# A change to a kernel

A Trainium2 kernel in raw Bass. Each change is traced through the code before it is run; then its result is given, and at the end why.

## The inputs

From the reference program:

~~~python
kernel_name = 'mk_gnn_ffn_d1_gnn_r8_d37eb0'
~~~

The reference program's inputs, by name, type and shape:

~~~text
x: float32 [6250, 256]
src: int32 [100000]
dst: int32 [100000]
L0_gnn_W1: float32 [512, 256]
L0_gnn_g1: float32 [512]
L0_gnn_b1: float32 [512]
L0_gnn_W2: float32 [256, 512]
L0_gnn_g2: float32 [256]
L0_gnn_b2: float32 [256]
L0_ffn_W1: float32 [256, 1024]
L0_ffn_b1: float32 [1024]
L0_ffn_Wg: float32 [1024, 8]
L0_ffn_bg: float32 [8]
L0_ffn_Wd: float32 [8, 1024, 256]
L0_ffn_bd: float32 [8, 256]
~~~

## The kernel

This version passes the check below. Parts that the changes do not touch are left out, as marked.

~~~python
from contextlib import ExitStack
import concourse.bass as bass
from concourse import mybir
F32, F16, I32, F32R = mybir.dt.float32, mybir.dt.float16, mybir.dt.int32, mybir.dt.float32r
I16, U8 = mybir.dt.int16, mybir.dt.uint8
ACT = mybir.ActivationFunctionType
ALU = mybir.AluOpType
AX = mybir.AxisListType
P = 128
N, C, IC, HID, NEXP, NE = 6250, 256, 512, 1024, 8, 100000
EPS = 1e-5
NT = -(-N // P)
NP_ = NT * P
LAST = N - (NT - 1) * P
KC, KI, KH = C // P, IC // P, HID // P
# ... lines 16 to 59 left out
def gnn_ffn_kernel(nc, x, src, dst, w1t, g1, b1, w2t, g2, b2, fw1, fb1, fwg, fbg, fwd, fbd, out, upto=99):
    with ExitStack() as ctx:
# ... lines 62 to 80 left out
        m.at = at
# ... lines 82 to 99 left out
        take = Place(m, R5)
# ... lines 101 to 106 left out
        m.id16 = small("id16", [P], F16)
# ... lines 108 to 143 left out
        m.ps = ctx.enter_context(nc.psum_tensor("ps", [P, 8, 512], F32))
# ... lines 145 to 148 left out
        m.xn_dram = nc.dram_tensor("xn_dram", [NP_, 2 * C], F16, kind="Internal").ap()
        m.w1_dram = nc.dram_tensor("w1_dram", [W1ITEMS, P, 2 * 512], F16, kind="Internal").ap()
        m.wd_dram = nc.dram_tensor("wd_dram", [WDITEMS, P, 2 * 512], F16, kind="Internal").ap()
# ... lines 152 to 154 left out
        m.sorted_h = nc.dram_tensor("sorted_h", [NEXP * REG + P, HID], F32, kind="Internal").ap()
# ... lines 156 to 172 left out
        m.gw = gate_weights(m)
# ... lines 174 to 196 left out
        last = dve.scalar_tensor_tensor(y, t, 1.5, y, ALU.add, ALU.mult)
# ... lines 198 to 202 left out
def prepare(nc, m, a):
# ... lines 204 to 212 left out
    at = lambda name, off, shape, dt: m.at(name, off, shape, dt)
# ... lines 214 to 218 left out
    take = Place(m, m.r3 + 37632)
# ... lines 220 to 224 left out
    take = Place(m, m.work)
# ... lines 226 to 228 left out
    tri, ones16, hist = take("tri", [P, P], F16), take("ones16", [P, P], F16), take("hist", [P, NT], F16)
# ... lines 230 to 243 left out
    S = m.short_sem
    s_pad, s_dst, s_src, s_low, s_words, s_packed, s_rows, s_kept = (S("a_" + n) for n in ("pad", "dst", "src", "low", "words", "packed", "rows", "kept"))
    s_const, s_oh, s_hist, s_histS, s_cnt, s_nrow = (S("a_" + n) for n in ("const", "oh", "hist", "histS", "cnt", "nrow"))
# ... lines 247 to 260 left out
    def sync(sp):
# ... lines 262 to 277 left out
        with nc.allow_non_contiguous_dma("batch norm's parameters to partitions"):
            for to, par in ((m.bn_g1, a.g1), (m.bn_b1, a.b1), (m.bn_g2, a.g2), (m.bn_b2, a.b2)):
                sp.dma_start(to[:, :], par.rearrange("(f p) -> p f", p=P)).then_inc(s_par, 16)
# ... lines 281 to 318 left out
    def gpsimd(pool):
        pool.iota(m.iota_r[:, :], [[1, P]], base=0, channel_multiplier=0, allow_small_or_imprecise_dtypes=True).then_inc(s_const, 1)
        pool.iota(m.iota_k[:, :], [[1, KEYS + 1]], base=0, channel_multiplier=0, allow_small_or_imprecise_dtypes=True).then_inc(s_const, 1)
        pool.memset(tri[:, :], 1.0).then_inc(s_const, 1)
# ... lines 323 to 377 left out
    def tensor(pe):
        pe.wait_ge(s_oh, 3)
# ... lines 380 to 386 left out
        pe.matmul(m.ps[:, 5, 0:NT], tri[:, :], hist[:, :], start=False, stop=True).then_inc(s_cnt, 1)
# ... lines 388 to 427 left out
    def vector(dve):
        link = chain_on(m, dve)
# ... lines 430 to 442 left out
        dve.scalar_tensor_tensor(half_words[:, :, 0], src_i[:, :], 2.0, low_i[:, :], ALU.mult, ALU.subtract).then_inc(s_words, 1)
        dve.wait_ge(s_const, 2)
        wide = lambda k, n: head_f[:, k, :].unsqueeze(2).to_broadcast([HP, NH, n])
        dve.tensor_tensor(oh_l[:, :, :], wide(0, P), m.iota_r[:HP, :].unsqueeze(1).to_broadcast([HP, NH, P]), ALU.is_equal).then_inc(s_oh, 1)
        high = m.iota_k[:HP, 0:NT].unsqueeze(1).to_broadcast([HP, NH, NT])
        dve.tensor_tensor(oh_h[:, :, :], wide(1, NT), high, ALU.is_equal).then_inc(s_oh, 1)
        dve.tensor_tensor(below[:, :, :], wide(1, NT), high, ALU.is_lt).then_inc(s_oh, 1)
# ... lines 450 to 506 left out
        dve.sem_inc(s_first, 1)
# ... lines 508 to 519 left out
        dve.sem_inc(s_col, 1)
# ... lines 521 to 525 left out
        for i in range(NT):
            if i == LISTS:
# ... lines 528 to 531 left out
                dve.sem_inc(s_lsp, 1)
# ... lines 533 to 536 left out
            dve.scalar_tensor_tensor(m.table1[:, i, C:], m.x[:, i, :], scale[:, i:i + 1], m.table1[:, i, :C],
                                     ALU.mult, ALU.subtract).then_inc(s_lo, 1)
# ... lines 539 to 547 left out
def store_table(sp, m, table, t0, t1, s_out):
    sp.dma_start(m.table_dram[t0 * P:t1 * P, :].rearrange("(t p) c -> p t c", p=P), table[:, t0:t1, :]).then_inc(s_out, 16)
# ... lines 550 to 564 left out
    order, at, extra = [], [], list(range(NBUILT, NG))
# ... lines 566 to 587 left out
def aggregate_tensors(m):
    a = Names()
    take = Place(m, m.work)
# ... lines 591 to 593 left out
    take = Place(m, x_at)
# ... lines 595 to 599 left out
    a.at, a.at_i, a.blk_i = take("x_at", [P, 1], F32), take("x_at_i", [1, 1], I32), take("x_blk_i", [1, 1], I32)
# ... lines 601 to 609 left out
    S = m.sem
    a.s_oh, a.s_build, a.s_adj = S("agg_oh"), S("agg_build"), S("agg_adj")
# ... lines 612 to 621 left out
def convert(m, a, args):
# ... lines 623 to 633 left out
    def load(sp, n):
# ... lines 635 to 640 left out
        if what == "abs":
            k, q = divmod(i, NEXP // 2)
            from_, to = args.fwd[2 * q:2 * q + 2, k * P:(k + 1) * P, :].rearrange("e p c -> p e c"), raw(n).rearrange("p (e c) -> p e c", c=C)
        elif what == "x":
            if i < XITEMS - 1:
                from_, to = args.x[2 * i * P:2 * (i + 1) * P, :].rearrange("(t p) c -> p t c", p=P), raw(n).rearrange("p (t c) -> p t c", c=C)
            else:
                sp.wait_ge(a.s_zero, 2)
                from_, to = args.x[(NT - 1) * P:N, :], raw(n)[:LAST, 0:C]
        elif what == "w1":
            k, half = divmod(i, 2)
            from_, to = args.fw1[k * P:(k + 1) * P, half * 512:(half + 1) * 512], raw(n)
        else:
            e, k = divmod(i, KH // 2)
            from_, to = args.fwd[e, 2 * k * P:2 * (k + 1) * P, :].rearrange("(t p) c -> p t c", p=P), raw(n).rearrange("p (t c) -> p t c", c=C)
        sp.dma_start(to, from_).then_inc(a.s_raw[n % RAWR], 16)
    def store(sp, n):
# ... lines 658 to 661 left out
        if what == "x":
            k = min(2, NT - 2 * i)
            to = m.xn_dram[2 * i * P:(2 * i + k) * P, :].rearrange("(t p) c -> p t c", p=P)
            from_ = parts(n)[:, 0:512 * k].rearrange("p (t c) -> p t c", c=512)
        else:
            to, from_ = (m.w1_dram if what == "w1" else m.wd_dram)[i, :, :], parts(n)
        sp.dma_start(to, from_).then_inc(a.s_put[(n - NABS) % PARTR], 16)
# ... lines 669 to 697 left out
    def low(dve, n):
# ... lines 699 to 713 left out
        if what == "x" and i == XITEMS - 1 - RAWR:
# ... lines 715 to 719 left out
            dve.sem_inc(a.s_cvlo, 1)
# ... lines 721 to 725 left out
def one_hots(dve, m, n):
# ... lines 727 to 734 left out
        last = dve.tensor_scalar(a.oh_k[:, n % OHR, i, :], m.iota_k[:, :], m.keyrem[:, 0, j, w:w + 1], None, ALU.is_equal)
    last.then_inc(a.s_oh, 1)
def build_group(pe, m, n):
    a, g = m.agg, n % GPB
    pe.wait_ge(a.s_oh, n + 1)
    if n >= 3:
        pe.wait_ge(a.s_adj, n - 2)
    at = 0
    for i in range(2):
        keys = window(2 * g + i)[2] * NT
        last = pe.matmul(m.ps[:, n % 3, at:at + keys], a.oh_r[:, n % OHR, i, :], a.oh_k[:, n % OHR, i, 0:keys],
                         start=True, stop=True)
# ... lines 747 to 758 left out
def self_loops(dve, m, q, piece):
    a = m.agg
    d0, d1, last = PIECES[piece]
    dve.wait_ge(a.s_adj, GPB * q + last + 1)
    diag = m.adj[:, q % 3, d0:d1, ORDER[q]]
    dve.tensor_tensor(diag, diag, m.id16[:, d0:d1], ALU.add).then_inc(a.s_loop, 1)
# ... lines 765 to 773 left out
def aggregate(nc, m, args, second, table, agg, dis, lead=None):
# ... lines 775 to 793 left out
    def again(eng, before, each, after=None):
# ... lines 795 to 806 left out
    def gather_one_hots(dve, n):
        if bat0 + n >= GOR:
            dve.wait_ge(a.s_gused, bat0 + n - GOR + 1)
        g, part = divmod(n, PT)
# ... lines 811 to 861 left out
    def v_again(dve):
        def before():
            def link(ins):
                ins.then_inc(a.x_init, 1)
                before.n += 1
                dve.wait_ge(a.x_init, before.n)
# ... lines 868 to 875 left out
            link(dve.tensor_tensor(a.cnt[:, :], m.bstart[:, 1:NT + 1], m.bstart[:, 0:NT], ALU.subtract))
# ... lines 877 to 881 left out
            for k in range(6):
                of, to, by = a.end[:, k % 2, :], a.end[:, 1 - k % 2, :], 1 << k
                dve.tensor_copy(to[:, 0:by], of[:, 0:by]).then_inc(a.x_end, 1)
                link(dve.tensor_tensor(to[:, by:NT], of[:, by:NT], of[:, 0:NT - by], ALU.add))
                dve.wait_ge(a.x_end, 6 * second + k + 1)
            link(dve.tensor_tensor(a.first[:, :], a.end[:, 0, :], a.cnt[:, :], ALU.subtract))
            link(dve.scalar_tensor_tensor(a.first[:, :], a.first[:, :], -float(XT * P), m.bstart[:, 0:NT], ALU.mult, ALU.add))
            link(dve.tensor_copy(a.sel[:, :], a.first[:, :]))
        def each(it):
            def link(ins, n):
                ins.then_inc(a.x_chain, 1)
                dve.wait_ge(a.x_chain, it * CHAIN + n)
# ... lines 894 to 903 left out
            link(dve.tensor_scalar(a.idl[:, :], m.id16[:, :], a.own[:, 0:1], None, ALU.mult), 11)
# ... lines 905 to 909 left out
            dve.sem_inc(a.x_at, 1)
            b = dve.value_load(a.blk_i[0:1, 0:1], min_val=0, max_val=NT - 1)
            dve.wait_ge(a.x_idx, it * 32 + 32)
            link(dve.tensor_scalar(a.loc[:, :], a.dst[:, :], a.base[:, 0:1], None, ALU.subtract), 17)
# ... lines 914 to 919 left out
            dve.sem_inc(a.x_tmp, 1)
# ... lines 921 to 928 left out
    def gather_batch(pe, n):
        g, part = divmod(n, PT)
        acc = m.ps[:, 5 + g % 2, :]
        if part == 0:
            if gb0 + g >= 2:
                pe.wait_ge(a.s_gev, gb0 + g - 1)
            pe.matmul(acc, m.id16[:, :], table[:, g, :], start=True, stop=False)
# ... lines 936 to 941 left out
    def turn_dense(pe, b):
        pe.wait_ge(a.s_dev, blk0 + b + 1)
        done = gb0 + sum(len(finished(i)) for i in range(b))
# ... lines 945 to 957 left out
    def t_main(pe):
        for i in range(nd + 1):
# ... lines 960 to 971 left out
            for c in range(NT):
# ... lines 973 to 985 left out
                if i < nd:
                    last = pe.matmul(acc, adj[:, :, c], table[:, c, :], start=c == 0, stop=c == NT - 1)
# ... lines 988 to 991 left out
    def t_again(pe):
        def each(it):
            pe.wait_ge(a.x_at, it + 1)
            pe.sem_inc(a.x_seen, 1)
# ... lines 996 to 998 left out
            pe.matmul(m.ps[:, 3, :], a.idl[:, :], table[:, bass.ds(b, 1), :].rearrange("p a c -> p (a c)"), start=True, stop=False)
# ... lines 1000 to 1038 left out
    def p_main(pool):
# ... lines 1040 to 1042 left out
        for n in range(nbat):
            g, part = divmod(n, PT)
# ... lines 1045 to 1050 left out
    def p_again(pool):
        def each(it):
            pool.wait_ge(a.x_idx, it * 32 + 32)
            pool.sem_inc(a.x_seen, 1)
# ... lines 1055 to 1087 left out
    def s_again(sp):
        def each(it):
            sp.wait_ge(a.x_at, it + 1)
            sp.sem_inc(a.x_seen, 1)
            at = sp.value_load(a.at_i[0:1, 0:1], min_val=0, max_val=NE)
            for to, pad in ((a.src, m.src_pad), (a.dst, m.dst_pad)):
                sp.dma_start(to[:, :], pad[bass.ds(at, XT * P)].rearrange("(p j) -> p j", j=XT)).then_inc(a.x_idx, 16)
# ... lines 1095 to 1126 left out
    def link(ins):
        m.chained += 1
        ins.then_inc(m.s_chain, 1)
        dve.wait_ge(m.s_chain, m.chained)
    return link
def linear(nc, m, a):
    take = Place(m, m.work)
# ... lines 1134 to 1140 left out
    take = Place(m, m.r4)
# ... lines 1142 to 1145 left out
    S = m.middle_sem
# ... lines 1147 to 1175 left out
    with nc.Block(no_gpsimd_drain=True) as block:
# ... lines 1177 to 1187 left out
        def _(pool):
# ... lines 1189 to 1192 left out
            pool.tensor_tensor(w2_lo[:, :, :], raw2[:, :, :], w2_hi[:, :, :].bitcast(F32), ALU.subtract).then_inc(s_w2lo, 1)
# ... lines 1194 to 1197 left out
            pool.tensor_tensor(rs[:, :], ve[:, :], mh[:, :], ALU.pow).then_inc(s_rs, 1)
# ... lines 1199 to 1207 left out
        def _(dve):
# ... lines 1209 to 1211 left out
            def w_low(q):
                f0, f1 = HALVES[q]
                dve.wait_ge(s_whi, q + 1)
                dve.tensor_tensor(w_lo[:, :, f0:f1], raw[:, :, f0:f1], w_hi[:, :, f0:f1].bitcast(F32), ALU.subtract).then_inc(s_wlo, 1)
            def low(s, par):
                dve.wait_ge(s_uhi, s + 1)
                dve.tensor_tensor(u_lo[:, par, :, :], m.agg1[:, :, cols1(s)], u_hi[:, par, :, :].bitcast(F32),
                                  ALU.subtract).then_inc(s_ulo, 1)
# ... lines 1220 to 1224 left out
            def step1(s, par, n):
                if n is None or n + 1 < NSB:
                    low(s + 1, 1 - par)
# ... lines 1228 to 1246 left out
            dve.tensor_tensor(m.aff_b1[:, :], m.bn_b1[:, :], tmp[:, :], ALU.subtract).then_inc(s_aff, 1)
# ... lines 1248 to 1253 left out
            dve.sem_inc(s_tlo, 4)
            def split(i, q, n):
# ... lines 1256 to 1258 left out
                dve.tensor_tensor(four(h_lo, q), h_all[:, :, :, bass.ds(i * P, P)], four(h_hi, q).bitcast(F32), ALU.subtract).then_inc(s_split, 1)
            def table_low(i, bank):
                dve.wait_ge(s_thi, i + 1)
                dve.scalar_tensor_tensor(m.table2[:, bass.ds(i, 1), C:].rearrange("p a c -> p (a c)"), m.ps[:, bank, 0:C],
                                         m.dis2[:, bass.ds(i, 1)], m.table2[:, bass.ds(i, 1), :C].rearrange("p a c -> p (a c)"),
                                         ALU.mult, ALU.subtract).then_inc(s_tlo, 1)
# ... lines 1265 to 1273 left out
        def _(act):
            act.sem_inc(s_h, 4)
# ... lines 1276 to 1279 left out
            def high(s, par):
                act.wait_ge(s_mm, 2 * s + 2)
                act.activation(u_hi[:, par, :, :], m.agg1[:, :, cols1(s)], ACT.Copy).then_inc(s_uhi, 1)
            def evacuate(s, par):
                for q in range(2):
                    act.wait_ge(s_mm, 2 * s + (q + 1 + 4))
                    act.activation(h_of[q][:, :, cols1(s)], m.ps[:, 4 * par + 2 * q:4 * par + 2 * q + 2, 0:SB], ACT.Copy).then_inc(s_h, 1)
            def step1(s, par, n):
                if n is None or n + 1 < NSB:
                    high(s + 1, 1 - par)
# ... lines 1290 to 1292 left out
                if n is None or n >= 1:
                    evacuate(s - 1, 1 - par)
# ... lines 1295 to 1304 left out
            def table_high(i, bank):
                act.wait_ge(s_mm2, i + (1 + 2))
                act.activation(m.table2[:, bass.ds(i, 1), :C].rearrange("p a c -> p (a c)"), m.ps[:, bank, 0:C], ACT.Copy,
# ... lines 1308 to 1321 left out
        def _(pe):
            pe.sem_inc(s_mm, 4)
            pe.wait_ge(s_wlo, 1)
            def step1(s, par, n):
                pe.wait_ge(s_ulo, s + 1)
                for q in range(2):
# ... lines 1328 to 1330 left out
                    for f in (2 * q, 2 * q + 1):
                        for t, (w, u) in enumerate(((w_hi, u_hi), (w_lo, u_hi), (w_hi, u_lo))):
                            for k in range(KC):
                                last = pe.matmul(m.ps[:, 4 * par + f, 0:SB], w[:, k, f * P:(f + 1) * P], u[:, par, k, :],
# ... lines 1335 to 1345 left out
            pe.sem_inc(s_mm2, 2)
# ... lines 1347 to 1356 left out
def finish_gnn(nc, m, a):
# ... lines 1358 to 1360 left out
    xnr = m.at("xn_ring", m.ring_at + RT * C * 4, [P, RT, 2 * C], F16)
    take = Place(m, m.work)
# ... lines 1363 to 1367 left out
    S = m.sem
    s_ve, s_mh, s_rs, s_aff, s_v, s_sum = (S("g_" + n) for n in ("ve", "mh", "rs", "aff", "v", "sum"))
    s_h, s_x1, s_ve3, s_rs3, s_shift3, s_wg = (S("g_" + n) for n in ("h", "x1", "ve3", "rs3", "shift3", "wg"))
# ... lines 1371 to 1374 left out
    gw = m.gw
    m.s_normed = S("g_normed")
    assert take.next <= m.work + 6144
    def sync(sp):
# ... lines 1379 to 1388 left out
        for q in range(len(groups) - RG):
            sp.wait_ge(s_x1, done[q])
            load(q + RG)
            if q == 3:
                sp.dma_start(gw.wg_raw[:, :, :], a.fwg.rearrange("(k p) e -> p k e", p=P)).then_inc(gw.s_par, 16)
                sp.dma_start(gw.bg[:, :], bass.AP(a.fbg.tensor, 0, [[0, P], [1, NEXP]])).then_inc(gw.s_par, 16)
        sp.dma_start(m.w1[:, :, :, :].rearrange("p n h c -> p n (h c)"), m.w1_dram.rearrange("n p f -> p n f")).then_inc(gw.s_w1, 16)
        sp.wait_ge(s_h, len(pairs))
    def gpsimd(pool, beside):
# ... lines 1398 to 1400 left out
        pool.tensor_tensor(rs2[:, :], ve2[:, :], mh[:, :KC], ALU.pow).then_inc(s_rs, 1)
        for q, (t0, k) in enumerate(groups):
            t = slice(t0, t0 + k)
            pool.wait_ge(s_ve3, q + 1)
            pool.tensor_tensor(rs3[:, t], ve3[:, t], mh[:, t], ALU.pow).then_inc(s_rs3, 1)
            if q in beside:
                beside[q]()
    def vector(dve, beside):
        link = chain_on(m, dve)
# ... lines 1410 to 1413 left out
        dve.scalar_tensor_tensor(ve2[:, :], e2[:, 0:1].to_broadcast([P, KC]), EPS, mv2[:, :, 1], ALU.mult, ALU.add).then_inc(s_ve, 1)
# ... lines 1415 to 1417 left out
        dve.tensor_tensor(b2[:, :], m.bn_b2[:, :], tmp[:, :], ALU.subtract).then_inc(s_aff, 1)
# ... lines 1419 to 1426 left out
        def stats(g):
# ... lines 1428 to 1430 left out
            for i in range(t0, t0 + k):
                dve.bn_stats(st3[:, i, :], m.rows[:, i, 0:C]).then_inc(s_sum, 1)
            if t0 + k == sum(groups[q]):
                first, n = groups[q]
                t = slice(first, first + n)
                dve.wait_ge(s_sum, first + n)
                for i in range(first, first + n):
                    last = dve.bn_aggr(mv3[:, i, :], st3[:, i, :])
                link(last)
                dve.tensor_scalar(ve3[:, t], mv3[:, t, 1], XSCALE ** -2, EPS * XSCALE ** -2, ALU.mult, ALU.add).then_inc(s_ve3, 1)
# ... lines 1441 to 1448 stand in the diff
            dve.wait_ge(s_rs3, q + 1)
            dve.scalar_tensor_tensor(shift3[:, t], mv3[:, t, 0], -1.0, rs3[:, t], ALU.mult, ALU.mult).then_inc(s_shift3, 1)
        for g in range(len(pairs) + 1):
            if g < len(pairs):
# ... lines 1453 to 1487 left out
    def tensor(pe, beside):
        for g, (t0, k) in enumerate(pairs):
# ... lines 1490 to 1495 left out
            for i in range(k):
                acc = m.ps[:, g % 4, i * C:(i + 1) * C]
                for n in range(2):
                    pe.matmul(acc, m.id16[:, :], xnr[:, (t0 + i) % RT, n * C:(n + 1) * C], start=n == 0, stop=False)
                for h in range(KC):
                    last = pe.matmul(acc[:, h * P:(h + 1) * P], m.agg2[:, h, (t0 + i) * P:(t0 + i + 1) * P], m.id32[:, :],
                                     start=False, stop=h == KC - 1)
# ... lines 1503 to 1509 stand in the diff
    lead.sync, lead.gpsimd, lead.vector, lead.scalar, lead.tensor = sync, gpsimd, vector, scalar, tensor
    return lead
def ffn_bounds(m, a):
    raw = m.at("w1f_abs", m.r1 + 20480, [P, KC, HID], F32)
    take = Place(m, m.r1 + 28672)
    wg_abs, babs = take("wg_abs", [P, KH, NEXP], F32), take("babs", [P, KH], F32)
    S = m.short_sem
    s_w1, s_b1, s_wabs, s_bp = (S("h_" + n) for n in ("w1", "b1", "wabs", "bp"))
    def on_sync(nc, sp):
        sp.dma_start(raw[:, :, :], a.fw1.rearrange("(k p) h -> p k h", p=P)).then_inc(s_w1, 16)
        with nc.allow_non_contiguous_dma("the bias of the hidden units to partitions"):
# ... lines 1521 to 1529 left out
        link = chain_on(m, dve)
# ... lines 1531 to 1541 left out
def ffn_powers(m):
# ... lines 1543 to 1552 left out
    def on_vector(dve, stage):
        link = chain_on(m, dve)
# ... lines 1555 to 1572 left out
        else:
# ... lines 1574 to 1579 left out
            inverse(inv[:, :], m.alpha[:, :])
            link(dve.tensor_scalar(m.beta[:, :], inv[:, :], low[:, 0:1], None, ALU.mult))
            dve.sem_inc(m.s_powers, 1)
    return turn, spread, on_vector
def ffn(nc, m, a, lead):
    m.wd = m.at("wd", m.wd_at, [P, NEXP, KH // 2, 2, 2, C], F16)
    gate(nc, m, a, lead)
QT, HFR, HRING = 4, 4, 6
UB = 3
LATER = 3
POOL_HIGH = (3,)
ACT_TURNED = (1, 3, 5, 7)
REG = 6400
MAXT = 56
assert MAXT * P >= N + NEXP * (P - 1) - P + 1 and REG >= NP_ + P
RW = C + 4
NQ = -(-NT // QT)
NPAIR = -(-NT // 2)
CHUNKS = NQ * KH
# ... lines 1599 to 1605 stand in the diff
    return g
def gate(nc, m, a, lead):
    rows = m.rows
    wg, bg = m.gw.wg, m.gw.bg
    take = Place(m, m.gw.next)
# ... lines 1611 to 1616 stand in the diff
    oh, ohf = take("oh", [P, 2, QT, NEXP], F16), take("ohf", [P, 2, QT, NEXP], F32)
    rk, slotf, slot = take("rk", [P, QT, NEXP], F32), take("slotf", [P, QT], F32), take("slot", [P, NT], I32)
    valid, aside = take("valid", [P, 1], F32), take("aside", [P, 1], F32)
    prow = take("prow", [P, RW], F32)
    tv, count_i, count = take("tv", [64, 1], F32), take("count_i", [64, NEXP], I32), take("count", [64, NEXP], F32)
    sums = take("sums", [64, 2, 4 + NEXP], F32)
    limit, after, mine = take("limit", [64, NEXP], F32), take("after", [64, NEXP], F32), take("mine", [64, NEXP], F32)
    before, most, table = take("before", [64, 1], F32), take("most", [64, 1], F32), take("table", [64, 2], F32)
# ... lines 1625 to 1629 left out
    take = Place(m, m.ff_at + 8192)
    xt_hi, xt_lo = take("q_xt_hi", [P, 2, KC, QT * P], F16), take("q_xt_lo", [P, 2, KC, QT * P], F16)
    hf = take("q_hf", [P, HFR, QT * P], F32)
    h_hi, h_lo = take("q_h16_hi", [P, HRING, QT * P], F16), take("q_h16_lo", [P, HRING, QT * P], F16)
    turned = [take(f"turned{n}", [P, QT, 4, KH, 32], F32) for n in range(2)]
    assert take.next <= m.r5 + 9120
    turned.append(m.at("turned2", m.rows_at, [P, QT, 4, KH, 32], F32))
    LENT = 16
    part_of = lambda i: (i >= 4) + (i >= 6)
    in_part = lambda k: sum(min(QT, NT - QT * i) for i in range(NQ) if part_of(i) == k)
    assert LENT * RW * 4 >= 4 * QT * HID
    buffer_of = [0, 1, 0, 1, 0, 2, 1, 0, 2, 1, 0, 2, 1]
    S = m.sem
    s_tr, s_xthi, s_xt, s_up, s_gelu, s_ahigh, s_phigh, s_low, s_mix = (S("q_" + n) for n in (
        "tr", "xthi", "xt", "up", "gelu", "ahigh", "phigh", "low", "mix"))
# ... lines 1645 to 1660 stand in the diff
                      prow[:, 0:C].unsqueeze(1).to_broadcast([P, HID // C, C])).then_inc(s_padded, 16)
        eng.dma_start(m.sorted_rows[at, :], prow[:, :]).then_inc(s_padded, 16)
    def pair_cols(p):
# ... lines 1664 to 1675 stand in the diff
            eng.wait_ge(s_hscat[buffer_of[i]], 16 * QT * len(held))
        elif buffer_of[i] == 2:
            eng.wait_ge(s_scat[0], 16 * LENT)
    def turned_views(c):
# ... lines 1680 to 1686 stand in the diff
        def _(sp):
            lead.sync(sp)
            sp.wait_ge(s_const, 8)
            for e in range(NEXP + 1):
                blank(sp, slice(e * REG, e * REG + P))
# ... lines 1692 to 1698 left out
            for n in range(3):
                sp.wait_ge(s_hscat[n], 16 * sum(tiles(i) for i in range(NQ) if buffer_of[i] == n))
# ... lines 1701 to 1703 left out
        def _(pool):
            pool.iota(rows[:, :, C].bitcast(I32), [[P, NT]], base=0, channel_multiplier=1).then_inc(s_const, 1)
            pool.memset(tri[:, :], 1.0).then_inc(s_init, 1)
            pool.memset(prow[:, :], 0.0).then_inc(s_init, 1)
            pool.memset(valid[:, :], 1.0).then_inc(s_init, 1)
            pool.memset(sums[:, :, :], 0.0).then_inc(s_init, 1)
            pool.wait_ge(s_init, 4)
            pool.affine_select(out=tri[:, :], in_=tri[:, :], compare_op=ALU.is_ge, fill=0.0,
# ... lines 1712 to 1716 left out
            for t in (run, m.reg_base):
# ... lines 1718 to 1727 left out
            def high(c):
                i, h = divmod(c, KH)
                wide = tiles(i) * P
                pool.wait_ge(s_gelu, c + 1)
                if c >= HRING:
                    pool.wait_ge(s_mix, c - HRING + 1)
                pool.tensor_scalar(h_hi[:, c % HRING, 0:wide], hf[:, c % HFR, 0:wide], m.beta[:, h:h + 1], None, ALU.mult).then_inc(s_phigh, 1)
            def scatter_turned(i):
                pool.wait_ge(s_slot, i + 1)
                for j in range(tiles(i)):
                    pool.indirect_dma_start(m.sorted_h, bass.IndirectOffsetOnAxis(ap=slot[:, QT * i + j:QT * i + j + 1], axis=0),
                                            turned[buffer_of[i]][:, j, :, :, :].rearrange("p b k w -> p (b k w)"), None).then_inc(s_hscat[buffer_of[i]], 16)
            def scatter_rows(i, some=slice(None)):
                pool.wait_ge(s_prob, i + 1)
                for j in range(tiles(i))[some]:
                    t = QT * i + j
                    pool.indirect_dma_start(m.sorted_rows, bass.IndirectOffsetOnAxis(ap=slot[:, t:t + 1], axis=0),
                                            rows[:, t, :], None).then_inc(s_scat[part_of(i)], 16)
            lead.gpsimd(pool, {})
            for i in range(NQ + 1):
# ... lines 1748 to 1750 left out
                if i == 1:
                    pool.wait_ge(s_padded, 32 * (NEXP + 1))
# ... lines 1753 to 1758 left out
            for n in range(3):
                pool.wait_ge(s_hscat[n], 16 * sum(tiles(i) for i in range(NQ) if buffer_of[i] == n))
                pool.wait_ge(s_scat[n], 16 * in_part(n))
            x_gpsimd(pool)
        @block.tensor
        def _(pe):
            def transpose(p):
# ... lines 1766 to 1772 stand in the diff
                                            rows[:, 2 * p + j, k * P:(k + 1) * P], m.id32[:, :])
                last.then_inc(s_tr, 1)
            def hidden(c):
                i, h = divmod(c, KH)
                wide = tiles(i) * P
                if h == 0:
                    pe.wait_ge(s_xt, min(2 * i + 2, NPAIR))
                if c >= UB:
                    pe.wait_ge(s_gelu, c - UB + 1)
                half, at = divmod(h * P, 512)
                for q, (w, x) in enumerate(((0, xt_hi), (1, xt_hi), (0, xt_lo))):
                    for k in range(KC):
                        last = pe.matmul(m.ps[:, c % UB, 0:wide], m.w1[:, 2 * k + half, w, at:at + P], x[:, i % 2, k, 0:wide],
                                         start=q == 0 and k == 0, stop=q == 2 and k == KC - 1)
                last.then_inc(s_up, 1)
            def turn_and_logits(c):
                i, h = divmod(c, KH)
# ... lines 1790 to 1804 stand in the diff
                pe.wait_ge(s_oh, i + 1)
# ... lines 1806 to 1816 stand in the diff
            pe.wait_ge(s_const, 9)
            for c in range(CHUNKS + 6):
                i, h = divmod(c, KH)
                if c < CHUNKS:
# ... lines 1821 to 1823 left out
                if LATER <= c < CHUNKS + LATER:
# ... lines 1825 to 1827 left out
            pe.wait_ge(s_table, 1)
            for k in range(2):
                last = pe.transpose(m.ps[0:1, XB, 64 * k:64 * k + 64], table[:, k:k + 1], m.id32[0:64, 0:64])
            last.then_inc(s_tableT, 1)
            pe.wait_ge(s_table, 2)
            pe.matmul(m.ps[:, XB, 0:64], m.ones[0:64, :], spread[:, :], start=True, stop=True).then_inc(s_tableT, 1)
            x_tensor(pe)
        @block.scalar
        def _(act):
# ... lines 1837 to 1841 left out
            def gelu(c):
                i, h = divmod(c, KH)
                wide = tiles(i) * P
# ... lines 1845 to 1847 left out
                act.activation(hf[:, c % HFR, 0:wide], m.ps[:, c % UB, 0:wide], ACT.Gelu, bias=m.b1f[:, h:h + 1],
                               scale=m.unscale[:, 0:1]).then_inc(s_gelu, 1)
            def high(c):
                i, h = divmod(c, KH)
                wide = tiles(i) * P
# ... lines 1853 to 1855 left out
                if c >= HRING:
                    act.wait_ge(s_mix, c - HRING + 1)
                act.activation(h_hi[:, c % HRING, 0:wide], hf[:, c % HFR, 0:wide], ACT.Copy, scale=m.beta[:, h:h + 1]).then_inc(s_ahigh, 1)
            def keep_turned(c):
                if c % KH not in ACT_TURNED:
                    return
                room_turned(act, c // KH)
                act.wait_ge(s_mix, c + 1)
                to, from_ = turned_views(c)
                act.activation(to, from_, ACT.Copy).then_inc(s_aturn, 1)
            def power(i):
                n = tiles(i)
                act.wait_ge(s_now, i + 1)
                if i >= 1:
                    act.wait_ge(s_prob, i)
                act.activation(powers[:, 0:n, :], now[:, 0:n, :], ACT.Tanh, scale=0.5).then_inc(s_pow, 1)
# ... lines 1872 to 1875 left out
            for c in range(CHUNKS + KH):
                i, h = divmod(c, KH)
                if c < CHUNKS:
                    gelu(c)
                if 1 <= c <= CHUNKS:
# ... lines 1881 to 1885 left out
                if LATER <= c < CHUNKS + LATER:
# ... lines 1887 to 1891 left out
        def _(dve):
            link = chain_on(m, dve)
            link(dve.memset(ones16[:, :], 1.0))
            def spare_slots():
                link(dve.tensor_scalar(aside[:, :], lane[:, :], float(NEXP * REG), None, ALU.add))
                link(dve.tensor_tensor(slotf[:, 0:1], aside[:, :], valid[:, :], ALU.mult))
                link(dve.tensor_tensor(aside[:, :], aside[:, :], slotf[:, 0:1], ALU.subtract))
            def xt_low(p):
                dve.wait_ge(s_xthi, p + 1)
                dve.tensor_tensor(xt_lo[pair_cols(p)], pair_bank(p), xt_hi[pair_cols(p)], ALU.subtract).then_inc(s_xt, 1)
            def low(c):
                i, h = divmod(c, KH)
                wide = tiles(i) * P
# ... lines 1905 to 1908 left out
                if c >= HRING:
                    dve.wait_ge(s_mix, c - HRING + 1)
                dve.scalar_tensor_tensor(h_lo[:, c % HRING, 0:wide], hf[:, c % HFR, 0:wide], m.beta[:, h:h + 1], h_hi[:, c % HRING, 0:wide],
                                         ALU.mult, ALU.subtract).then_inc(s_low, 1)
            def keep_turned(c):
                if c % KH in ACT_TURNED:
                    return
                room_turned(dve, c // KH)
# ... lines 1917 to 1938 stand in the diff
                lk(dve.tensor_tensor(ohf[:, par, t, :], sc[:, t, :], best[:, t].unsqueeze(2).to_broadcast([P, n, NEXP]), ALU.is_equal), 7)
                if n == 1:
                    link(dve.tensor_scalar(ohf[:, par, 0, :], ohf[:, par, 0, :], valid[:, 0:1], None, ALU.mult))
                dve.tensor_copy(oh[:, par, t, :], ohf[:, par, t, :]).then_inc(s_oh, 1)
            def place(i):
                n, par = tiles(i), i % 2
                t = slice(0, n)
                def lk(ins, k):
# ... lines 1947 to 1956 stand in the diff
                dve.tensor_copy(slot[:, QT * i:QT * i + n], slotf[:, t]).then_inc(s_slot, 1)
            def probability(i):
                n = tiles(i)
                t = slice(0, n)
                dve.wait_ge(s_pow, i + 1)
# ... lines 1962 to 1966 left out
                dve.tensor_scalar(rows[:, QT * i:QT * i + n, C + 3], total[:, t], m.inv_g[:, 0:1], None, ALU.mult).then_inc(s_prob, 1)
            def tile_table(beside):
                ends = slice(4, 4 + NEXP)
                every = slice(0, 64)
                link(dve.scalar_tensor_tensor(count_i[:, :], run[every, :], float(P - 1), m.reg_base[every, :], ALU.add, ALU.subtract))
                dve.scalar_tensor_tensor(limit[:, :], run[every, :], -float(P), m.reg_base[every, :], ALU.add, ALU.subtract)
# ... lines 1973 to 1981 left out
                link(dve.tensor_scalar(after[:, :], sums[:, 0, ends], tv[:, 0:1], None, ALU.is_le, ALU.add, accum_out=table[:, 1:2]))
                dve.tensor_scalar(limit[:, :], limit[:, :], 0.0, None, ALU.max)
                link(dve.tensor_tensor(after[:, :], after[:, :], count[:, :], ALU.mult))
                dve.tensor_scalar(mine[:, :], m.iota_k[every, 0:NEXP], table[:, 1:2], None, ALU.is_equal)
# ... lines 1986 to 1988 left out
                link(dve.tensor_tensor(before[:, :], tv[:, :], before[:, :], ALU.subtract))
                link(dve.tensor_scalar(within[:, :], before[:, :], float(P), most[:, 0:1], ALU.mult, ALU.min))
                link(dve.scalar_tensor_tensor(table[:, 0:1], table[:, 1:2], float(REG), within[:, :], ALU.mult, ALU.add))
                dve.tensor_scalar(table[:, 1:2], table[:, 1:2], float(NEXP - 1), None, ALU.min).then_inc(s_table, 1)
                dve.wait_ge(s_tableT, 1)
                dve.tensor_copy(m.tile_tab[0:1, :, :].rearrange("p a t -> p (a t)"), m.ps[0:1, XB, 0:128]).then_inc(m.s_tab, 1)
                link(dve.scalar_tensor_tensor(twice[:, :], before[:, :], float(P), within[:, :], ALU.mult, ALU.subtract))
                dve.tensor_scalar(spread[:, :], m.id32[every, 0:64], twice[:, 0:1], None, ALU.mult).then_inc(s_table, 1)
                beside()
                dve.wait_ge(s_tableT, 2)
                dve.tensor_scalar(m.again[:, :], m.ps[:, XB, 0:64], lane[:, 0:1], float(NP_), ALU.is_gt, ALU.mult).then_inc(m.s_again, 1)
            def bias_parts():
# ... lines 2001 to 2005 left out
                link(dve.scalar_tensor_tensor(bd_parts[lower, :], bd[lower, :], g_up[lower, 0:1], bd_parts[lower, :].bitcast(F32),
                                              ALU.mult, ALU.subtract))
                dve.wait_ge(s_scat[1], 16 * 2 * QT)
                dve.tensor_tensor(m.bd_rows[:, :, :], bd_parts[:, :].bitcast(F32).unsqueeze(1).to_broadcast([64, NEXP, C]),
                                  own[:, :].unsqueeze(2).to_broadcast([64, NEXP, C]), ALU.mult).then_inc(m.s_bdp, 1)
# ... lines 2011 to 2013 left out
                    xt_low(p)
            lead.vector(dve, {22: first})
            dve.wait_ge(s_const, 9)
            spare_slots()
            xt_low(2)
            for c in range(CHUNKS + 7):
                i, h = divmod(c, KH)
                if c < CHUNKS:
                    low(c)
                if h == 3 and 2 * i + 3 < NPAIR:
                    xt_low(2 * i + 3)
                if h == 7 and 2 * i + 4 < NPAIR:
# ... lines 2026 to 2031 stand in the diff
                    place(i - 1)
                if c == 8 * KH + 5:
                    bias_parts()
                if h == 6 and 0 <= i - 1 < NQ - 1:
# ... lines 2036 to 2042 left out
def experts(nc, m, a):
    back = m.at("back", m.rows_at, [P, HB, 4, KH, 32], F32)
    assert 4 * HB * HID <= 16 * RW * 4
    take = Place(m, m.rows_at + 24 * RW * 4)
# ... lines 2047 to 2050 left out
    take = Place(m, m.ff_at + 8192)
    kept = take("kept", [P, BODY, HID], F32)
    h_hi, h_lo = take("h16_hi", [P, HB, KH, P], F16), take("h16_lo", [P, HB, KH, P], F16)
    assert take.next <= m.r5 + 9120
    S = m.sem
# ... lines 2056 to 2069 left out
    def sync(sp):
        for i in range(MAXT):
# ... lines 2072 to 2075 left out
            from_ = m.sorted_h[bass.ds(at, P), :].rearrange("(b t) (h w) -> h t b w", t=32, h=4)
            for h in range(4):
                sp.dma_start(kept[32 * h:32 * h + 32, q, :].rearrange("p (b w) -> p b w", b=4), from_[h]).then_inc(s_kept[q], 16)
    def gpsimd(pool):
        pool.sem_inc(s_out, HB)
        pool.sem_inc(s_used, BODY)
        pool.wait_ge(m.s_again, 1)
        for i in range(MAXT):
            q = i % BODY
            pool.wait_ge(s_row[q], 16 * (i // BODY + 1))
            if i >= HB:
                pool.wait_ge(s_st[q % HB], 16 * (i // HB))
                pool.sem_inc(s_used, 1)
# ... lines 2089 to 2097 left out
    def tensor(pe):
        pe.sem_inc(s_down, HB)
# ... lines 2100 to 2114 left out
    def scalar(act):
        act.sem_inc(s_part, HB)
# ... lines 2117 to 2140 left out
    def vector(dve):
        dve.sem_inc(s_low, HB)
# ... lines 2143 to 2146 left out
        def step(i, q, k, n):
# ... lines 2148 to 2151 left out
            dve.tensor_tensor(h_lo[:, q % HB, :, :].rearrange("p k (b w) -> p k b w", b=4), by_chunk(back[:, q % HB, :, :, :]),
                              h_hi[:, q % HB, :, :].rearrange("p k (b w) -> p k b w", b=4), ALU.subtract).then_inc(s_low, 1)
# ... lines 2154 to 2178 left out
~~~

## The check

Each version is built for the chip and then run in the instruction-level simulator with its race detector on. The run must end, and the outputs must be finite and agree with the reference within bounds. A version can fail by a data race, a semaphore race, a deadlock, NaN or inf, wrong values, a read of memory that it has not written, or a refusal by the build. The simulator fills memory that was never written with NaN and refuses most reads of bytes that still belong to an earlier tile.

## Change 1, to the kernel above

~~~diff
--- before.py
+++ after.py
@@ -1441,8 +1441,9 @@
         def logit_weights():
             dve.wait_ge(gw.s_par, 32)
             link(dve.tensor_tensor(gw.wg_raw[:, :, :], gw.wg_raw[:, :, :], m.alpha[:, :].unsqueeze(2).to_broadcast([P, KH, NEXP]), ALU.mult))
-            link(dve.tensor_copy(gw.wg[:, :, 0:NEXP], gw.wg_raw[:, :, :]))
-            dve.tensor_tensor(gw.wg[:, :, NEXP:], gw.wg_raw[:, :, :], gw.wg[:, :, 0:NEXP], ALU.subtract).then_inc(s_wg, 1)
+            dve.tensor_copy(gw.wg[:, :, 0:P], m.id16[:, :].unsqueeze(1).to_broadcast([P, KH, P])).then_inc(s_wg, 1)
+            link(dve.tensor_copy(gw.wg[:, :, P:P + NEXP], gw.wg_raw[:, :, :]))
+            dve.tensor_tensor(gw.wg[:, :, P + NEXP:], gw.wg_raw[:, :, :], gw.wg[:, :, P:P + NEXP], ALU.subtract).then_inc(s_wg, 1)
         def shifts(q):
             first, n = groups[q]
             t = slice(first, first + n)
@@ -1503,7 +1504,7 @@
             last.then_inc(s_h, 1)
             if g in beside:
                 beside[g]()
-        pe.wait_ge(s_wg, 1)
+        pe.wait_ge(s_wg, 2)
         pe.wait_ge(gw.s_w1, 16)
         pe.wait_ge(s_x1, len(pairs))
     lead = Names()
@@ -1599,7 +1600,7 @@
 def gate_weights(m):
     g = Names()
     take = Place(m, m.work + 6144)
-    g.wg_raw, g.wg = take("wg_raw", [P, KH, NEXP], F32), take("wg", [P, KH, 2 * NEXP], F16)
+    g.wg_raw, g.wg = take("wg_raw", [P, KH, NEXP], F32), take("wg", [P, KH, P + 2 * NEXP], F16)
     g.bg = take("bgB", [P, NEXP], F32)
     g.next = take.next
     g.s_w1, g.s_par = m.sem("i_w1"), m.sem("i_par")
@@ -1611,6 +1612,7 @@
     tri, ones16 = take("tri", [P, P], F16), take("ones16", [P, P], F16)
     prio, run = take("prio", [P, NEXP], F32), take("run", [P, NEXP], F32)
     mx = take("mx", [P, QT], F32)
+    logits = take("logits", [P, QT, 2 * NEXP], F32)
     now, powers = take("now", [P, QT, NEXP], F32), take("powers", [P, QT, NEXP], F32)
     total = take("total", [P, QT], F32)
     sc, best = take("sc", [P, QT, NEXP], F32), take("best", [P, QT], F32)
@@ -1645,16 +1647,16 @@
     s_aturn, s_dturn = S("q_aturn"), S("q_dturn")
     s_hscat = [S(f"q_hscat{n}") for n in range(3)]
     s_scat = [S(f"q_scat{n}") for n in range(3)]
-    (s_const, s_oh, s_rk, s_slot, s_init, s_choose, s_place, s_lgfree, s_now, s_pow, s_prob, s_padded, s_table, s_tableT) = (S("i_" + n) for n in (
-        "const", "oh", "rk", "slot", "init", "choose", "place", "lgfree", "now", "pow", "prob", "padded", "table", "tableT"))
+    (s_const, s_oh, s_rk, s_slot, s_init, s_choose, s_place, s_sum, s_now, s_pow, s_prob, s_padded, s_table, s_tableT) = (S("i_" + n) for n in (
+        "const", "oh", "rk", "slot", "init", "choose", "place", "sum", "now", "pow", "prob", "padded", "table", "tableT"))
     m.s_wd, m.s_tab, m.s_bdp, m.s_again = S("i_wd"), S("i_tab"), S("i_bdp"), S("i_again")
     s_bd0, s_bd, s_sel = S("i_bd0"), S("i_bd"), S("i_sel")
-    LB, XB, TURN, RANKS = (3, 5), 4, 6, 256
+    XB, TURN, RANKS = 3, 4, 160
     tiles = lambda i: min(QT, NT - QT * i)
     pair_tiles = lambda p: min(2, NT - 2 * p)
     highs_by_act = lambda c: sum(n % KH not in POOL_HIGH for n in range(c))
     turns_by_act = lambda c: sum(n % KH in ACT_TURNED for n in range(c))
-    logit_bank = lambda i: LB[i % 2]
+    rank_bank = lambda i: TURN + 2 * (i % 2)
     rank_cols = lambda j: slice(RANKS + j * NEXP, RANKS + (j + 1) * NEXP)
     def blank(eng, at):
         eng.dma_start(m.sorted_h[at, :].rearrange("p (b c) -> p b c", c=C),
@@ -1664,12 +1666,15 @@
         i, half = divmod(p, 2)
         return (slice(None), i % 2, slice(None), slice(half * 2 * P, (half * 2 + pair_tiles(p)) * P))
     def pair_bank(p):
-        bank = 7 if p == 1 else XB
+        bank = (4, 7)[p] if p < 2 else XB
         return m.ps[:, bank, :].rearrange("p (k n) -> p k n", k=KC)[:, :, 0:pair_tiles(p) * P]
     def wait_turned(eng, c):
         if c:
             eng.wait_ge(s_aturn, turns_by_act(c))
             eng.wait_ge(s_dturn, c - turns_by_act(c))
+    def slots(c):
+        at = TURN + 2 * (c % 2)
+        return m.ps[:, at:at + 2, :].rearrange("p b (s w) -> p (b s) w", s=2)
     def room_turned(eng, i):
         held = [n for n in range(i) if buffer_of[n] == buffer_of[i]]
         if held:
@@ -1680,7 +1685,7 @@
         i, h = divmod(c, KH)
         n = tiles(i)
         return (turned[buffer_of[i]][:, 0:n, :, h, :],
-                m.ps[:, TURN + c % 2, 0:n * P].rearrange("p (j b w) -> p j b w", b=4, w=32))
+                slots(c)[:, 0:n, 0:P].rearrange("p j (b w) -> p j b w", w=32))
     x_sync, x_gpsimd, x_tensor, x_scalar, x_vector = experts(nc, m, a)
     with nc.Block(no_gpsimd_drain=True) as block:
         @block.sync
@@ -1766,7 +1771,7 @@
                 pe.wait_ge(m.s_normed, min(2 * p + 2, NT))
                 if p >= 2:
                     pe.wait_ge(s_xt, p)
-                bank = 7 if p == 1 else XB
+                bank = (4, 7)[p] if p < 2 else XB
                 for j in range(pair_tiles(p)):
                     for k in range(KC):
                         last = pe.transpose(m.ps[:, bank, k * 2 * P + j * P:k * 2 * P + (j + 1) * P],
@@ -1790,15 +1795,11 @@
                 pe.wait_ge(s_low, c + 1)
                 if c >= 2:
                     wait_turned(pe, c - 1)
-                if h == 0 and i >= 2:
-                    pe.wait_ge(s_lgfree, i - 1)
-                    pe.wait_ge(s_slot, i - 1)
+                    pe.wait_ge(s_sum, c - 1)
                 for j in range(tiles(i)):
                     for n, part in enumerate((h_hi, h_lo)):
                         tokens = part[:, c % HRING, j * P:(j + 1) * P]
-                        pe.matmul(m.ps[:, TURN + c % 2, j * P:(j + 1) * P], tokens, m.id16[:, :], start=n == 0, stop=n == 1)
-                        last = pe.matmul(m.ps[:, logit_bank(i), 16 * j:16 * j + 16], tokens, wg[:, h, :],
-                                         start=h == 0 and j == 0 and n == 0, stop=h == KH - 1 and j == tiles(i) - 1 and n == 1)
+                        last = pe.matmul(slots(c)[:, j, 0:P + 2 * NEXP], tokens, wg[:, h, :], start=n == 0, stop=n == 1)
                 last.then_inc(s_mix, 1)
             def ranks(i):
                 n, par = tiles(i), i % 2
@@ -1806,11 +1807,11 @@
                 if i >= 1:
                     pe.wait_ge(s_slot, i)
                 for j in range(n):
-                    pe.matmul(m.ps[:, logit_bank(i), rank_cols(j)], tri[:, :], oh[:, par, j, :], start=True, stop=j == 0)
+                    pe.matmul(m.ps[:, rank_bank(i), rank_cols(j)], tri[:, :], oh[:, par, j, :], start=True, stop=j == 0)
                     for b in range(j):
-                        pe.matmul(m.ps[:, logit_bank(i), rank_cols(j)], ones16[:, :], oh[:, par, b, :], start=False, stop=b == j - 1)
+                        pe.matmul(m.ps[:, rank_bank(i), rank_cols(j)], ones16[:, :], oh[:, par, b, :], start=False, stop=b == j - 1)
                 for j in range(n):
-                    last = pe.matmul(m.ps[:, logit_bank(i), rank_cols(QT)], ones16[:, :], oh[:, par, j, :],
+                    last = pe.matmul(m.ps[:, rank_bank(i), rank_cols(QT)], ones16[:, :], oh[:, par, j, :],
                                      start=j == 0, stop=j == n - 1)
                 last.then_inc(s_rk, 1)
             lead.tensor(pe, {16: lambda: transpose(0), 18: lambda: transpose(1)})
@@ -1917,22 +1918,30 @@
                 dve.wait_ge(s_mix, c + 1)
                 to, from_ = turned_views(c)
                 dve.tensor_copy(to, from_).then_inc(s_dturn, 1)
+            def sum_logits(c):
+                i, h = divmod(c, KH)
+                to, from_ = logits[:, 0:tiles(i), :], slots(c)[:, 0:tiles(i), P:P + 2 * NEXP]
+                dve.wait_ge(s_mix, c + 1)
+                if h == 0:
+                    dve.tensor_copy(to, from_).then_inc(s_sum, 1)
+                else:
+                    dve.wait_ge(s_sum, c)
+                    dve.tensor_tensor(to, to, from_, ALU.add).then_inc(s_sum, 1)
             def choose(i):
                 n, par = tiles(i), i % 2
                 t = slice(0, n)
                 def lk(ins, k):
                     ins.then_inc(s_choose, 1)
                     dve.wait_ge(s_choose, i * 7 + k)
-                dve.wait_ge(s_mix, KH * (i + 1))
+                dve.wait_ge(s_sum, KH * (i + 1))
                 if i >= 1:
                     dve.wait_ge(s_pow, i)
-                ps = m.ps[:, logit_bank(i), 0:16 * n].rearrange("p (t e) -> p t e", e=16)
+                ps = logits[:, t, :]
                 l = now[:, t, :]
                 lk(dve.scalar_tensor_tensor(l, ps[:, :, 0:NEXP], m.inv_g[:, 0:1], bg[:, :].unsqueeze(1).to_broadcast([P, n, NEXP]), ALU.mult, ALU.add), 1)
                 lk(dve.scalar_tensor_tensor(l, ps[:, :, NEXP:], m.inv_g[:, 0:1], l, ALU.mult, ALU.add), 2)
                 lk(dve.tensor_reduce(mx[:, t], l, AX.X, ALU.max), 3)
                 lk(dve.tensor_tensor(l, l, mx[:, t].unsqueeze(2).to_broadcast([P, n, NEXP]), ALU.subtract), 4)
-                dve.sem_inc(s_lgfree, 1)
                 dve.sem_inc(s_now, 1)
                 lk(dve.scalar_tensor_tensor(sc[:, t, :], l, 0.0, prio[:, :].unsqueeze(1).to_broadcast([P, n, NEXP]), ALU.is_equal, ALU.mult), 5)
                 lk(dve.tensor_reduce(best[:, t], sc[:, t, :], AX.X, ALU.max), 6)
@@ -1947,10 +1956,10 @@
                     ins.then_inc(s_place, 1)
                     dve.wait_ge(s_place, i * 4 + k)
                 dve.wait_ge(s_rk, i + 1)
-                lk(dve.tensor_tensor(rk[:, t, :], m.ps[:, logit_bank(i), RANKS:RANKS + NEXP * n].rearrange("p (t e) -> p t e", e=NEXP),
+                lk(dve.tensor_tensor(rk[:, t, :], m.ps[:, rank_bank(i), RANKS:RANKS + NEXP * n].rearrange("p (t e) -> p t e", e=NEXP),
                                      run[:, :].unsqueeze(1).to_broadcast([P, n, NEXP]), ALU.add), 1)
                 lk(dve.tensor_tensor(rk[:, t, :], rk[:, t, :], ohf[:, par, t, :], ALU.mult), 2)
-                lk(dve.tensor_tensor(run[:, :], run[:, :], m.ps[:, logit_bank(i), rank_cols(QT)], ALU.add), 3)
+                lk(dve.tensor_tensor(run[:, :], run[:, :], m.ps[:, rank_bank(i), rank_cols(QT)], ALU.add), 3)
                 lk(dve.tensor_reduce(slotf[:, t], rk[:, t, :], AX.X, ALU.add), 4)
                 if n == 1:
                     link(dve.tensor_tensor(slotf[:, t], slotf[:, t], aside[:, :], ALU.add))
@@ -2026,6 +2035,7 @@
                     xt_low(2 * i + 4)
                 if 2 <= c < CHUNKS + 2:
                     keep_turned(c - 2)
+                    sum_logits(c - 2)
                 if h == 1 and 0 <= i - 1 < NQ:
                     choose(i - 1)
                 if h == 3 and 0 <= i - 1 < NQ:
~~~

### Trace

1. The diff, hunk by hunk:
   - `logit_weights`: `gw.wg` gets an identity in columns 0:128, the high half in 128:136 and the low half in 136:144. `s_wg` is raised twice.
   - `tensor` of the lead waits `s_wg` 2.
   - `gate_weights`: `wg` becomes [128, 8, 144] F16.
   - `gate`: new SBUF `logits` [128, 4, 16] F32.
   - Semaphores: `s_lgfree` goes, `s_sum` comes. `XB, TURN, RANKS = 3, 4, 160`, and `rank_bank(i)` is bank 4 or 6.
   - `pair_bank` and `transpose`: banks 4, 7, then 3. New `slots(c)`: banks 4,5 or 6,7, four slots of 256 columns.
   - `turned_views`: reads `slots(c)`.
   - `turn_and_logits`: one matmul pair per tile with 144 columns. The waits on `s_lgfree` and `s_slot` go; a wait on `s_sum` comes.
   - `ranks` and `place`: use `rank_bank`.
   - New `sum_logits` on the Vector queue, and `choose` reads `logits`.

2. Weights. The identity copy raises `s_wg` to 1. The linked high copy is waited for before the subtract reads it, and the subtract raises `s_wg` to 2. Every column 0:144 is written, and `pe.wait_ge(s_wg, 2)` counts both increments. `m.id16` is 128 wide, and the broadcast reads it only. Closed.

3. Space. `wg` grows from 256 to 2304 bytes and `logits` adds 256. All later names use `take` from `m.gw.next`, so they shift. The bound on this region is not in the printed lines.

4. Shapes. `m.ps[:, at:at+2, :]` is 2 x 512 fp32, split into four slots of 256. Slots 0,1 lie in bank 4 and 2,3 in bank 5 for even c. A matmul of 144 columns stays in one bank. Rank columns are 160:200 of the first bank, so bytes 0:144 and 256:400 of the slots do not touch them.

5. Do the start flags hurt? The Trainium skill's PSUM page says a first matmul clears the bits, not the data, of its whole bank. Each slot's pair n = 0, 1 is complete before the next start, and `ranks` closes each group before the next. No open group is cut.

6. Early banks. `transpose(0)` uses bank 4 and `transpose(1)` bank 7, beside lead banks 0 to 3. `transpose(2)` in bank 3 has the wait `s_xt` 2; the lead ends with `s_x1` at `len(pairs)`, though the loop line calling it is left out. `turn(0)` writes banks 4,5, and `hidden(0)` has waited for `s_xt` 2, so both early pairs were read. Closed.

7. `sum_logits`. c=0: copy, `s_sum` 1. c=1: waits `s_sum` 1, adds, 2. c=7: 8. `choose(0)` runs at loop c=9, after `sum_logits(7)`, and waits for 8. `sum_logits(8)` overwrites at loop c=10, after `lk` steps 1 and 2 were waited for. The last call, c=103, gives 104 = 8*13, which `choose(12)` wants. Sound.

8. Reuse by the turn matmul. `turn(c)` waits for `wait_turned(c - 1)` and `s_sum` c-1, so chunks 0 to c-2 are fully read before their banks are overwritten. For c=2, `s_sum` 1 and the turn of chunk 0 are done. That closes chunk against chunk.

9. Is the rank data in bank 4 or 6 guarded against the turn matmuls? `place(1)` runs at Vector loop c=19, after `sum_logits(17)`, and reads `m.ps[:, 6, 160:...]` in its steps 1 and 3. `turn(19)` writes banks 6,7. It waits for `s_low` 20 (`low(19)` precedes `place(1)` in that trip), for turned chunks up to 17, and for `s_sum` 18 (also before `place(1)`). None of these waits covers `place(1)`. The old `pe.wait_ge(s_slot, i - 1)` is removed, and before, turns used banks 6,7 while ranks used 3,5. The remaining `s_slot` wait is in `ranks`, which is only the next block's. So TensorE may write bank 6 while VectorE reads it.

10. Is there another direction? `ranks(1)` writes bank 6 after `s_oh` 2. Its exact place in the TensorE loop is left out. The loop length `CHUNKS + 6` admits h up to 5, with `turn(18)` just before. That turn guarantees evacuation only to chunk 16. Chunk 17, banks 6,7, belongs to ScalarE (`17 % 8 = 1` is in `ACT_TURNED`) and may still be being read. An h of 4 leaves chunks 16 and 17 open instead. No printed wait joins ScalarE's read of chunk 17 to `ranks(1)`.

11. Two readers. For odd c, ScalarE's `keep_turned` and VectorE's `sum_logits` both start on `s_mix` c+1 and read the same bank: ScalarE columns 0:128 and VectorE columns 128:144. At c=1 both read banks 6,7. `sum_logits(1)` waits for `s_mix` 2 and `s_sum` 1; neither comes from ScalarE. The Trainium skill's PSUM page says ScalarE-read with VectorE-read of one bank and quadrant at once raises a collision, even at disjoint columns. Formerly logits were in a bank apart from the turned data, so this pair is new.

12. Deadlock? `place(1)` needs `ranks(1)`. With h = 5 that needs `turn(18)`, thus `low(18)` and `s_sum` 17, both issued at Vector trip 18. No cycle arises.

13. Tail. The table transposes use bank 3 in place of 4, and the gate's pair reads of bank 3 have ended by then through the `xt_low` and table chains. Which banks `x_tensor` writes first is left out.

14. Weighing. Bytes are disjoint and values sound, so only bank sharing remains. The first meeting is at chunk 1, ScalarE beside VectorE on banks 6,7. The firmest are the TensorE write of `turn(19)` against the read of `place(1)`, and `ranks(1)` against ScalarE's chunk 17. All are unordered accesses of one bank by two engines. The forecast is a PSUM bank conflict; the doubt is whether the detector counts disjoint columns.

Verdict before the run: it fails with a data race (chance of passing: 36 in 100).

### Result

The version failed with a data race.

~~~text
PsumBankConflict: PSUM bank conflict (core 0): DVE READ(ps) and the earlier Activation READ(ps) both use PSUM bank 6, partitions 0-31, and nothing orders them: the earlier instruction is Activation instruction #1143 and engine DVE is only synchronized with Activation instructions through #1142.
Prior Instruction I-25169 : ACT Activation wait:S[q_mix]>=2 out=[dt.float32@turned0_17399_set+32:[[4096, 128], [256, 16], [1, 32]]] in=[dt.float32@ps_set+3072:[[4096, 128], [256, 4], [1, 128]], 0, 1, 0] func=ActivationFunctionType.Copy  update:S[q_aturn]++1
Current Instruction I-26735 : DVE TensorTensor wait:S[i_sum]>=1 out=[dt.float32@logits_17359_set:[[64, 128], [1, 64]]] in=[dt.float32@logits_17359_set:[[64, 128], [1, 64]], dt.float32@ps_set+3200:[[4096, 128], [256, 4], [1, 16]]] op=AluOpType.add  update:S[i_sum]++1
~~~

## Trying a fix

Step 11 found this. DVE TensorTensor with `S[i_sum]>=1` is `sum_logits(1)`; Activation #1143 with `S[q_mix]>=2` is ScalarE's `keep_turned(1)`. Both read bank 6, and DVE is synchronized only through #1142. Steps 9 and 10's gaps around the ranks are mended too.

~~~diff
--- before.py
+++ after.py
@@ -1657,5 +1657,5 @@
     highs_by_act = lambda c: sum(n % KH not in POOL_HIGH for n in range(c))
     turns_by_act = lambda c: sum(n % KH in ACT_TURNED for n in range(c))
-    rank_bank = lambda i: TURN + 2 * (i % 2)
+    rank_bank = lambda i: TURN + 2
     rank_cols = lambda j: slice(RANKS + j * NEXP, RANKS + (j + 1) * NEXP)
     def blank(eng, at):
@@ -1797,4 +1797,6 @@
                     wait_turned(pe, c - 1)
                     pe.wait_ge(s_sum, c - 1)
+                if h == 3 and i >= 1:
+                    pe.wait_ge(s_slot, i)
                 for j in range(tiles(i)):
                     for n, part in enumerate((h_hi, h_lo)):
@@ -1807,4 +1809,7 @@
                 if i >= 1:
                     pe.wait_ge(s_slot, i)
+                seen = min(CHUNKS, KH * (i + 1) + 2)
+                wait_turned(pe, seen)
+                pe.wait_ge(s_sum, seen)
                 for j in range(n):
                     pe.matmul(m.ps[:, rank_bank(i), rank_cols(j)], tri[:, :], oh[:, par, j, :], start=True, stop=j == 0)
@@ -1923,4 +1928,6 @@
                 to, from_ = logits[:, 0:tiles(i), :], slots(c)[:, 0:tiles(i), P:P + 2 * NEXP]
                 dve.wait_ge(s_mix, c + 1)
+                if c % KH in ACT_TURNED:
+                    dve.wait_ge(s_aturn, turns_by_act(c + 1))
                 if h == 0:
                     dve.tensor_copy(to, from_).then_inc(s_sum, 1)
~~~

`s_aturn` puts each odd chunk's sum after ScalarE's read. Ranks stay in bank 6: they wait for chunks through `KH * (i + 1) + 1` to be read, and the next turn there, at h 3, waits for `s_slot`. The risk is a deadlock if the left-out call of `ranks` comes before h 4, or if ScalarE's `power` precedes the needed `keep_turned`; the loop lengths make both unlikely. Space does not change. Chance of passing: 79 in 100.

The patched version passed the check.

The run confirms that the patched program ends and that VectorE's odd-chunk reads are ordered; it was not run on a chip. The patch cures the fault and gives up the overlap of the two engines' reads of one odd chunk. The rank hunks had no run alone, and the forecast guessed at the left-out `ranks` and `power` calls. "Ranks stay in bank 6" is false for even blocks, whose ranks `TURN + 2 * (i % 2)` put in bank 4.

## Why change 1 failed

The rule is in the Trainium skill's PSUM page: two engines must not access one bank and quadrant at once, reads against reads included, even at disjoint columns. Before the change each turned chunk had one reader, and the logits lay apart in bank 3 or 5. By that page a chip would be harmed where the reads overlap: `PSUM_COLLISION`, status 1004, and mostly wrong data for colliding readers.

The trace in hindsight. The verdict was right, by the real cause, which step 11 found. Step 4 names its ranges wrongly: 0:144 and 256:400 are fp32 columns, not bytes. Step 14 called the two rank conflicts the firmest, while the message reports step 11's pair. Step 7's counts hold, and step 9 holds on the printed lines; neither rank conflict was reported by a run, and the patched version adds waits against both. Step 3 is wrong that all later names use `take` from `m.gw.next`: `bgB` is taken before `g.next` is set, and `q_xt_hi` and the names taken with it are placed from `m.ff_at + 8192`. Step 10 rests on a left-out call position for `ranks`, steps 3 and 13 on left-out sizes or first writes. The result settles step 14's doubt: the detector counts disjoint columns of a bank, and read against read.

To carry over. When a change packs two results into one PSUM bank, list every engine that reads or writes that bank: accesses of one bank and quadrant by two engines, ScalarE and VectorE reads included, must be ordered by semaphores, directly or through other waits, even at disjoint columns.
